# A change to a kernel

A Trainium2 kernel in raw Bass for eight cores. Each change is traced through the code before it is run; then its result is given, and at the end why.

## The inputs

From the reference program:

~~~python
kernel_name = 'mk_seq_preln_d1_jaxref_1024_676e24'
def setup_inputs(seed: int = 0):
    np.random.seed(seed)
    _w = jnp.asarray
    def _L0_attn_setup():
        import jax, jax.numpy as jnp
        import numpy as np
        key = jax.random.key(seed)
        k1, k2, k3 = jax.random.split(key, 3)
        B, S, D, N = (2, 2048, 1024, 16)
        H = D // N
        x = jax.random.normal(k1, (B, S, D), dtype=jnp.float32)
        W_qkv = jax.random.normal(k2, (N, D, 3 * H), dtype=jnp.float32) / np.sqrt(D).astype(np.float32)
        W_out = jax.random.normal(k3, (N, H, D), dtype=jnp.float32) / np.sqrt(D).astype(np.float32)
        return {'x': x, 'W_qkv': W_qkv, 'W_out': W_out}
    _L0_attn_in = _L0_attn_setup()
    def _L0_ffn_setup():
        import jax, jax.numpy as jnp
        import numpy as np
        B, S, D = (4, 2048, 1024)
        N_EXPERTS, EXPERT_SIZE = (16, 256)
        WIDTH = N_EXPERTS * EXPERT_SIZE
        key = jax.random.key(seed)
        k_x, k_w1, k_w2, k_g = jax.random.split(key, 4)
        x = jax.random.normal(k_x, (B, S, D), dtype=jnp.float32)
        w1 = jax.random.normal(k_w1, (D, WIDTH), dtype=jnp.float32) / np.sqrt(D).astype(np.float32)
        b1 = jnp.zeros((WIDTH,), dtype=jnp.float32)
        w2 = jax.random.normal(k_w2, (WIDTH, D), dtype=jnp.float32) / np.sqrt(WIDTH).astype(np.float32)
        b2 = jnp.zeros((D,), dtype=jnp.float32)
        return {'x': x, 'w1': w1, 'b1': b1, 'w2': w2, 'b2': b2}
    _L0_ffn_in = _L0_ffn_setup()
    _d = {
        "L0_attn_x": _L0_attn_in["x"],
        "L0_attn_W_qkv": _L0_attn_in["W_qkv"],
        "L0_attn_W_out": _L0_attn_in["W_out"],
        "L0_ffn_w1": _L0_ffn_in["w1"],
        "L0_ffn_b1": _L0_ffn_in["b1"],
        "L0_ffn_w2": _L0_ffn_in["w2"],
        "L0_ffn_b2": _L0_ffn_in["b2"],
    }
    _x0 = _d["L0_attn_x"]
    _d["L0_attn_x"] = jax.random.normal(jax.random.fold_in(jax.random.key(seed), 1), (8, 2048, 1024), dtype=_x0.dtype)
    del _x0
    return _d
~~~

## The kernel

This version passes the check below.

~~~python
import numpy as np
from contextlib import ExitStack
import concourse.bass as bass
import concourse.mybir as mybir
from concourse.bass_utils import run_bass_kernel_spmd
F32 = mybir.dt.float32
BF16 = mybir.dt.bfloat16
AF = mybir.ActivationFunctionType
ALU = mybir.AluOpType
AP = bass.AP
S = 2048
D = 1024
NH = 16
HD = 64
NPAIR = NH // 2
TC = 16
DC = 8
W1N = 4096
NWW = 32
TF = 512
NG = S // TF
EPS = 1e-5
MASKBIG = 3e38
STEPS = [(qb, j) for qb in range(4) for j in range(4 * qb + 4)]
NST = len(STEPS)
NSTEP = NPAIR * NST
FILL = [8 if j == 0 else 0 if j == 4 * qb + 3 else 1 for qb, j in STEPS]
def step_cols(n):
    pair, si = divmod(n, NST)
    qb, j = STEPS[si]
    qlo = max(128 * j, 512 * qb)
    return pair, qb, j, qlo, 512 * (qb + 1) - qlo, qlo - 512 * qb
def is_last(n):
    qb, j = STEPS[n % NST]
    return j == 4 * qb + 3
def is_diag(n):
    qb, j = STEPS[n % NST]
    return j >= 4 * qb
def diags(n):
    return 16 * (n // NST) + sum(is_diag(i) for i in range(n % NST))
def build_program():
    nc = bass.Bass("TRN2", target_bir_lowering=False)
    x_d = nc.dram_tensor("x", [S, D], F32, kind="ExternalInput")
    wqk_d = nc.dram_tensor("wqk", [NPAIR, 128, DC * 256], F32, kind="ExternalInput")
    wv_d = nc.dram_tensor("wv", [128, DC * D], F32, kind="ExternalInput")
    wout_d = nc.dram_tensor("wout", [NH, HD, D], F32, kind="ExternalInput")
    w1_d = nc.dram_tensor("w1", [D, W1N], F32, kind="ExternalInput")
    b1_d = nc.dram_tensor("b1", [128, NWW], F32, kind="ExternalInput")
    w2_d = nc.dram_tensor("w2", [W1N, D], F32, kind="ExternalInput")
    b2_d = nc.dram_tensor("b2", [1, D], F32, kind="ExternalInput")
    identf_d = nc.dram_tensor("identf", [128, 128], F32, kind="ExternalInput")
    maskd_d = nc.dram_tensor("maskd", [128, 128], F32, kind="ExternalInput")
    y_d = nc.dram_tensor("y", [S, D], F32, kind="ExternalOutput")
    w1b_d = nc.dram_tensor("w1b", [8, 128, DC * 512], BF16, kind="Internal")
    w2b_d = nc.dram_tensor("w2b", [128, NWW * D], BF16, kind="Internal")
    with ExitStack() as ctx:
        def sb(name, shape, dt):
            return ctx.enter_context(nc.sbuf_tensor(name, shape, dt))
        def sem(name):
            return ctx.enter_context(nc.semaphore(name))
        x_sb = sb("x_sb", [128, TC, D], F32)
        lnf_sb = sb("lnf_sb", [128, DC, S], BF16)
        wstage = sb("wstage", [128, 8, 1024], BF16)
        identb = sb("identb_sb", [128, 128], BF16)
        maskd = sb("maskd_sb", [128, 128], BF16)
        b1c_sb = sb("b1c_sb", [128, NWW], F32)
        ones_sb = sb("ones_sb", [128, 128], BF16)
        WB_sb = sb("WB_sb", [128, D], F32)
        WBp_sb = sb("WBp_sb", [128, NPAIR, HD], F32)
        with nc.sbuf_tensor("lntm_sb", [128, 4, D], BF16) as lntm_sb:
            pass
        osc_sb = sb("osc_sb", [128, 2, 1024], F32)
        bst_sb = sb("bst_sb", [128, 2, 12], F32)
        bag_sb = sb("bag_sb", [128, 16, 2], F32)
        rsd_sb = sb("rsd_sb", [128, 16, 2], F32)
        cst_sb = sb("cst_sb", [128, 1], F32)
        actx = ExitStack()
        def asb(name, shape, dt):
            return actx.enter_context(nc.sbuf_tensor(name, shape, dt))
        v_all = asb("v_all", [128, TC, NPAIR, 192], BF16)
        qpair = asb("qpair", [128, 2, S], BF16)
        kpair = asb("kpair", [128, 2, S], BF16)
        p_sb = asb("p_sb", [128, 3, 1024], BF16)
        rec_sb = asb("rec_sb", [128, 512], F32)
        t_sb = asb("t_sb", [128, TC, 128], BF16)
        actx.close()
        w2hi_sb = sb("w2hi_sb", [128, 16, D], BF16)
        h1_sb = sb("h1_sb", [128, NWW, TF], BF16)
        lnf2_sb = sb("lnf2_sb", [128, 2, DC, TF], BF16)
        arena = ctx.enter_context(nc.psum_tensor([128, 8, 512], F32))
        AR = 8 * 512
        def bankap(b, n=512, row0=0, rows=128):
            return AP(arena, row0 * AR + b * 512, [[AR, rows], [1, n]])
        def w2ap(ww, col):
            if ww < 16:
                return AP(lnf_sb, ww * D + col, [[16 * D, 128], [1, 512]])
            return AP(w2hi_sb, (ww - 16) * D + col, [[16 * D, 128], [1, 512]])
        def slotap(s, dims):
            return AP(wstage, s * 1024, [[8 * 1024, 128]] + dims)
        x_in = [sem(f"x_in{i}") for i in range(4)]
        cst_in, mask_in, b1_in = sem("cst_in"), sem("mask_in"), sem("b1_in")
        wout_in = [sem(f"wout_in{i}") for i in range(4)]
        wv_in = [sem(f"wv_in{i}") for i in range(8)]
        wqk_in = [sem(f"wqk_in{i}") for i in range(4)]
        w1_cast, w2_cast = sem("w1_cast"), sem("w2_cast")
        w1b_in = [sem(f"w1b_in{i}") for i in range(2)]
        w2b_in = [sem(f"w2b_in{i}") for i in range(4)]
        b2_in, y_out = sem("b2_in"), sem("y_out")
        pe_wb, pe_tp, pe_v, pe_qk = sem("pe_wb"), sem("pe_tp"), sem("pe_v"), sem("pe_qk")
        pe_s, pe_pv = sem("pe_s"), sem("pe_pv")
        pe_f1, pe_f2 = sem("pe_f1"), sem("pe_f2")
        act_sd, act_lnf, act_v = sem("act_sd"), sem("act_lnf"), sem("act_v")
        act_p, act_rec = sem("act_p"), sem("act_rec")
        dve_init, dve_wb, dve_st = sem("dve_init"), sem("dve_wb"), sem("dve_st")
        dve_rstd, dve_ln, dve_qk = sem("dve_rstd"), sem("dve_ln"), sem("dve_qk")
        dve_oc, dve_t, dve_mask = sem("dve_oc"), sem("dve_t"), sem("dve_mask")
        dve_h1, dve_y = sem("dve_h1"), sem("dve_y")
        pool_b2, pool_ones = sem("pool_b2"), sem("pool_ones")
        def sync(e):
            for q in range(4):
                if q > 0:
                    e.wait_ge(x_in[q - 1], 16)
                e.dma_start(
                    AP(x_sb, q * 4 * D, [[TC * D, 128], [D, 4], [1, D]]),
                    AP(x_d, q * 4 * 128 * D, [[D, 128], [128 * D, 4], [1, D]]),
                ).then_inc(x_in[q], 16)
            e.dma_start(b1c_sb[:, :], b1_d.ap()).then_inc(b1_in, 16)
            def w1_load(n):
                e.dma_start(
                    slotap(4 * (n % 2), [[1, DC * 512]]),
                    AP(w1b_d, (n % 8) * 128 * DC * 512, [[DC * 512, 128], [1, DC * 512]]),
                ).then_inc(w1b_in[n % 2], 16)
            e.wait_ge(w1_cast, 16 * 8)
            for n in range(2):
                e.wait_ge(pe_qk, 48 + 16 * n)
                w1_load(n)
            e.wait_ge(w2_cast, 16 * 8)
            for i in range(4):
                if i == 2:
                    e.wait_ge(pe_pv, NSTEP)
                buf = lnf_sb if i < 2 else w2hi_sb
                e.dma_start(
                    AP(buf, (i % 2) * 8 * D, [[16 * D, 128], [1, 8 * D]]),
                    AP(w2b_d, i * 8 * D, [[NWW * D, 128], [1, 8 * D]]),
                ).then_inc(w2b_in[i], 16)
            for g in range(NG):
                for n in range(8 * g + 2, min(8 * g + 10, 8 * NG)):
                    e.wait_ge(pe_f1, 4 * (n - 2) + 4)
                    w1_load(n)
                for i in range(8 * g, 8 * g + 8):
                    e.wait_ge(dve_y, i + 1)
                    e.dma_start(
                        AP(y_d, (i // 2) * 128 * D + 512 * (i % 2), [[D, 128], [1, 512]]),
                        x_sb[:, i // 2, 512 * (i % 2):512 * (i % 2) + 512],
                    ).then_inc(y_out, 16)
            e.wait_ge(b1_in, 16)
            for i in range(4):
                e.wait_ge(x_in[i], 16)
                e.wait_ge(w2b_in[i], 16)
            for i in range(2):
                e.wait_ge(w1b_in[i], 16 * 16)
            e.wait_ge(y_out, 16 * 8 * NG)
        def gpsimd(e):
            e.dma_start(identb[:, :], identf_d.ap()).then_inc(cst_in, 16)
            e.dma_start(maskd[:, :], maskd_d.ap()).then_inc(mask_in, 16)
            for k in range(4):
                if k == 0:
                    e.wait_ge(x_in[0], 16)
                e.dma_start(
                    slotap(2 * k, [[1024, 2], [1, 1024]]),
                    AP(wout_d, k * 256 * D, [[D, 128], [128 * D, 2], [1, D]]),
                ).then_inc(wout_in[k], 16)
            for dc in range(DC):
                e.wait_ge(pe_wb, dc // 2 + 1)
                e.dma_start(
                    slotap(dc, [[1, D]]), AP(wv_d, dc * D, [[DC * D, 128], [1, D]])
                ).then_inc(wv_in[dc], 16)
            e.memset(
                AP(v_all, 64, [[TC * NPAIR * 192, 128], [192, TC * NPAIR], [1, 64]]), 1.0
            ).then_inc(pool_ones)
            e.wait_ge(dve_wb, 1)
            e.dma_start(WB_sb[:, :], AP(b2_d, 0, [[0, 128], [1, D]])).then_inc(b2_in, 16)
            for n in range(NPAIR):
                if n == 0:
                    e.wait_ge(pe_v, TC)
                if n >= 4:
                    e.wait_ge(pe_qk, 8 * (n - 4) + 8)
                e.dma_start(
                    slotap(2 * (n % 4), [[1, DC * 256]]),
                    AP(wqk_d, n * 128 * DC * 256, [[DC * 256, 128], [1, DC * 256]]),
                ).then_inc(wqk_in[n % 4], 16)
                if n >= 4:
                    for k in range(2 * n - 8, 2 * n - 6):
                        e.dma_start(
                            AP(w1b_d, k * 128 * DC * 512, [[DC * 512, 128], [512, DC], [1, 512]]),
                            AP(w1_d, 512 * k, [[W1N, 128], [128 * W1N, DC], [1, 512]]),
                        ).then_inc(w1_cast, 16)
                        e.dma_start(
                            AP(w2b_d, 4 * k * D, [[NWW * D, 128], [D, 4], [1, D]]),
                            AP(w2_d, 4 * k * 128 * D, [[D, 128], [128 * D, 4], [1, D]]),
                        ).then_inc(w2_cast, 16)
            e.wait_ge(b2_in, 16)
            for c in range(TC):
                e.wait_ge(dve_ln, TC + c + 1)
                e.tensor_add(x_sb[:, c, :], x_sb[:, c, :], WB_sb[:, :]).then_inc(pool_b2)
            e.wait_ge(cst_in, 16)
            e.wait_ge(mask_in, 16)
            e.wait_ge(w1_cast, 16 * 8)
            e.wait_ge(w2_cast, 16 * 8)
            for i in range(4):
                e.wait_ge(wout_in[i], 16)
            for i in range(8):
                e.wait_ge(wv_in[i], 16)
            for i in range(4):
                e.wait_ge(wqk_in[i], 32)
        def tensor(e):
            def transposes(buf, bank):
                for dc in range(DC):
                    mm = e.matmul(
                        AP(arena, bank * 512 + dc * 128, [[AR, 128], [1, 128]]),
                        lntm_sb[:, buf, dc * 128:(dc + 1) * 128], identb[:, :],
                        start=True, stop=True, skip_group_check=True)
                mm.then_inc(pe_tp)
            def v_chunk(c):
                e.wait_ge(act_lnf, c + 1)
                if c == 1:
                    e.wait_ge(dve_wb, 1)
                if c >= 2:
                    e.wait_ge(act_v, c - 1)
                for h in range(2):
                    for dc in range(DC):
                        if c == 0 and h == 0:
                            e.wait_ge(wv_in[dc], 16)
                        mm = e.matmul(
                            bankap(4 + 2 * (c % 2) + h),
                            lnf_sb[:, dc, c * 128:(c + 1) * 128],
                            wstage[:, dc, h * 512:(h + 1) * 512],
                            start=(dc == 0), stop=(dc == DC - 1),
                            skip_group_check=True)
                mm.then_inc(pe_v)
            def qk(pair, m):
                ch, dc = divmod(m, DC)
                g, isk, done = ch // 2, ch % 2, 8 * pair + ch
                if m == 0:
                    e.wait_ge(wqk_in[pair % 4], 16 * (pair // 4 + 1))
                if dc == 0 and done >= 2:
                    e.wait_ge(dve_qk, done - 1)
                mm = e.matmul(
                    bankap(6 + isk),
                    AP(wstage, (pair % 4) * 2048 + dc * 256 + isk * 128,
                       [[8 * 1024, 128], [1, 128]]),
                    lnf_sb[:, dc, g * 512:(g + 1) * 512],
                    start=(dc == 0), stop=(dc == DC - 1), skip_group_check=True)
                if dc == DC - 1:
                    mm.then_inc(pe_qk)
            def score(n):
                pair, qb, j, qlo, w, off = step_cols(n)
                pr, bank = pair % 2, 2 * (n % 2)
                if j == 0:
                    e.wait_ge(dve_qk, 8 * pair + 2 * qb + 2)
                for h in range(2):
                    mm = e.matmul(
                        AP(arena, (bank + h) * 512 + off, [[AR, 128], [1, w]]),
                        kpair[h * 64:(h + 1) * 64, pr, j * 128:(j + 1) * 128],
                        qpair[h * 64:(h + 1) * 64, pr, qlo:qlo + w],
                        start=True, stop=True, skip_group_check=True)
                mm.then_inc(pe_s)
            def pv(n):
                pair, qb, j, _, w, off = step_cols(n)
                if is_diag(n):
                    e.wait_ge(dve_mask, diags(n + 1))
                for h in range(2):
                    mm = e.matmul(
                        AP(arena, (4 + h) * 512 + off, [[AR, 128], [1, w]]),
                        v_all[:, j, pair, 64 * h:64 * h + 128],
                        AP(p_sb, (n % 3) * 1024 + h * 512, [[3 * 1024, 128], [1, w]]),
                        start=(j == 0), stop=(j == 4 * qb + 3), skip_group_check=True)
                mm.then_inc(pe_pv)
            e.wait_ge(dve_init, 1)
            for kc in range(DC):
                if kc % 2 == 0:
                    e.wait_ge(wout_in[kc // 2], 16)
                for h in range(2):
                    mm = e.matmul(
                        bankap(6 + h), ones_sb[:, 0:128],
                        wstage[:, kc, h * 512:(h + 1) * 512],
                        start=(kc == 0), stop=(kc == DC - 1), skip_group_check=True)
                if kc % 2 == 1:
                    mm.then_inc(pe_wb)
            e.wait_ge(cst_in, 16)
            for c in range(TC):
                e.wait_ge(dve_ln, c + 1)
                if c >= 2:
                    e.wait_ge(act_lnf, c - 1)
                transposes(c % 4, 2 * (c % 2))
                if c >= 2:
                    v_chunk(c - 2)
            v_chunk(TC - 2)
            v_chunk(TC - 1)
            e.wait_ge(act_lnf, TC)
            e.wait_ge(act_v, TC)
            for m in range(64):
                qk(0, m)
            score(0)
            score(1)
            e.wait_ge(pool_ones, 1)
            for n in range(NSTEP):
                pair, qb, j, _, _, _ = step_cols(n)
                m = sum(FILL[:n % NST])
                fill = range(m, m + FILL[n % NST]) if pair + 1 < NPAIR else ()
                e.wait_ge(act_p, n + 1)
                if n + 2 < NSTEP:
                    score(n + 2)
                if j == 0:
                    for m in fill:
                        qk(pair + 1, m)
                    if n > 0:
                        e.wait_ge(dve_oc, 2 * (4 * pair + qb))
                pv(n)
                if j > 0:
                    for m in fill:
                        qk(pair + 1, m)
            e.wait_ge(dve_oc, 8 * NPAIR)
            for t in range(4):
                e.wait_ge(dve_ln, TC + t + 1)
                if t >= 2:
                    e.wait_ge(act_lnf, TC + t - 1)
                transposes(t, 4 + 2 * (t % 2))
            for g in range(NG):
                e.wait_ge(act_lnf, TC + 4 * g + 4)
                for ww in range(NWW):
                    n = NWW * g + ww
                    if ww % 4 == 0:
                        e.wait_ge(w1b_in[(n // 4) % 2], 16 * (n // 8 + 1))
                    if n >= 4:
                        e.wait_ge(dve_h1, n - 3)
                    for dc in range(DC):
                        mm = e.matmul(
                            bankap(ww % 4, TF),
                            AP(wstage, 4 * ((n // 4) % 2) * 1024 + dc * 512 + (ww % 4) * 128,
                               [[8 * 1024, 128], [1, 128]]),
                            lnf2_sb[:, g % 2, dc, :],
                            start=(dc == 0), stop=(dc == DC - 1), skip_group_check=True)
                    mm.then_inc(pe_f1)
                    if g + 1 < NG and ww in (16, 18, 20, 22):
                        t = (ww - 16) // 2
                        e.wait_ge(dve_ln, TC + 4 * (g + 1) + t + 1)
                        if t > 0:
                            e.wait_ge(act_lnf, TC + 4 * (g + 1) + t)
                        transposes(t, 4)
                for i in range(8 * g, 8 * g + 8):
                    c2, dh = (i // 2) % 4, i % 2
                    if i >= 2:
                        e.wait_ge(dve_y, i - 1)
                    for ww in range(NWW):
                        if i == 0 and ww % 8 == 0:
                            e.wait_ge(w2b_in[ww // 8], 16)
                        if i == 8 * g and ww >= 28:
                            e.wait_ge(dve_h1, NWW * g + ww + 1)
                        mm = e.matmul(
                            bankap(6 + dh), h1_sb[:, ww, 128 * c2:128 * c2 + 128],
                            w2ap(ww, 512 * dh),
                            start=(ww == 0), stop=(ww == NWW - 1), skip_group_check=True)
                    mm.then_inc(pe_f2)
        def scalar(e):
            def std(k, i0):
                e.wait_ge(dve_st, 4 * k + 4)
                e.activation(
                    AP(rsd_sb, i0 * 2, [[32, 128], [2, 4]]),
                    AP(bag_sb, i0 * 2 + 1, [[32, 128], [2, 4]]),
                    AF.Sqrt, bias=cst_sb[:, 0:1]).then_inc(act_sd)
            def lnf_evict(idx, dst, bank):
                e.wait_ge(pe_tp, idx + 1)
                e.activation(
                    dst, AP(arena, bank * 512, [[AR, 128], [128, 8], [1, 128]]),
                    AF.Identity).then_inc(act_lnf)
            def v_evict(c):
                e.wait_ge(pe_v, c + 1)
                e.activation(
                    AP(v_all, c * NPAIR * 192,
                       [[TC * NPAIR * 192, 128], [192, NPAIR], [128, 2], [1, HD]]),
                    AP(arena, (4 + 2 * (c % 2)) * 512,
                       [[AR, 128], [128, NPAIR], [64, 2], [1, HD]]),
                    AF.Identity).then_inc(act_v)
            e.wait_ge(dve_init, 2)
            std(0, 0)
            for c in range(TC):
                if c % 4 == 0 and c < 12:
                    std(c // 4 + 1, c + 4)
                lnf_evict(c, lnf_sb[:, :, c * 128:c * 128 + 128], 2 * (c % 2))
                if c >= 2:
                    v_evict(c - 2)
            v_evict(TC - 2)
            v_evict(TC - 1)
            def reciprocal(ep):
                e.wait_ge(dve_oc, 2 * ep + 2)
                if ep >= 1:
                    e.wait_ge(dve_t, ep)
                e.activation(rec_sb[0:64, :], osc_sb[64:128, ep % 2, 0:512], AF.Ln)
                e.activation(rec_sb[64:128, :], osc_sb[0:64, ep % 2, 512:1024], AF.Ln)
                e.drain()
                e.activation(rec_sb[:, :], rec_sb[:, :], AF.Exp, scale=-1.0).then_inc(act_rec)
            ep = 0
            for n in range(NSTEP):
                _, _, _, _, w, off = step_cols(n)
                e.wait_ge(pe_s, n + 1)
                if n >= 3:
                    e.wait_ge(pe_pv, n - 2)
                e.activation(
                    AP(p_sb, (n % 3) * 1024, [[3 * 1024, 128], [512, 2], [1, w]]),
                    AP(arena, 2 * (n % 2) * 512 + off, [[AR, 128], [512, 2], [1, w]]),
                    AF.Exp, scale=0.125).then_inc(act_p)
                if n >= 3 and is_last(n - 3):
                    reciprocal(ep)
                    ep += 1
            reciprocal(ep)
            for g in range(NG):
                std(4 + g, 4 * (g % 2))
                for t in range(4):
                    lnf_evict(
                        TC + 4 * g + t, lnf2_sb[:, g % 2, :, t * 128:t * 128 + 128],
                        4 + 2 * (t % 2) if g == 0 else 4)
        def vector(e):
            def stats(src, idx):
                pb = idx % 2
                e.drain()
                e.bn_stats(bst_sb[:, pb, 0:6], x_sb[:, src, 0:512])
                e.bn_stats(bst_sb[:, pb, 6:12], x_sb[:, src, 512:1024])
                e.drain()
                e.bn_aggr(bag_sb[:, idx, :], bst_sb[:, pb, :]).then_inc(dve_st)
            def rstd(k, i0):
                e.drain()
                e.wait_ge(act_sd, k + 1)
                e.reciprocal(
                    AP(rsd_sb, i0 * 2 + 1, [[32, 128], [2, 4]]),
                    AP(rsd_sb, i0 * 2, [[32, 128], [2, 4]])).then_inc(dve_rstd)
            def normalize(k, src, idx, buf, used):
                if used > 0:
                    e.wait_ge(pe_tp, used)
                e.drain()
                e.wait_ge(dve_rstd, k + 1)
                e.tensor_scalar(
                    lntm_sb[:, buf, :], x_sb[:, src, :],
                    bag_sb[:, idx, 0:1], rsd_sb[:, idx, 1:2],
                    op0=ALU.subtract, op1=ALU.mult).then_inc(dve_ln)
            def qk_evict(pair, ch):
                dst = kpair if ch % 2 else qpair
                g = ch // 2
                e.wait_ge(pe_qk, 8 * pair + ch + 1)
                e.tensor_copy(
                    dst[:, pair % 2, g * 512:(g + 1) * 512], bankap(6 + ch % 2)
                ).then_inc(dve_qk)
            def mask(n):
                e.wait_ge(act_p, n + 1)
                p = AP(p_sb, (n % 3) * 1024, [[3 * 1024, 128], [512, 2], [1, 128]])
                e.tensor_tensor(
                    p, p, AP(maskd, 0, [[128, 128], [0, 2], [1, 128]]), op=ALU.min
                ).then_inc(dve_mask)
            def o_copy(n):
                pair, qb, _, _, _, _ = step_cols(n)
                ep = 4 * pair + qb
                e.wait_ge(pe_pv, n + 1)
                for h in range(2):
                    e.tensor_copy(
                        osc_sb[:, ep % 2, h * 512:(h + 1) * 512], bankap(4 + h)
                    ).then_inc(dve_oc)
            def o_finish(ep):
                pair, qb = divmod(ep, 4)
                e.wait_ge(act_rec, ep + 1)
                e.tensor_mul(
                    AP(rec_sb, 0, [[512, 128], [32, 16], [1, 32]]),
                    AP(rec_sb, 0, [[512, 128], [32, 16], [1, 32]]),
                    AP(WBp_sb, pair * HD + 16 * qb, [[NPAIR * HD, 128], [1, 16], [0, 32]]))
                e.drain()
                for h in range(2):
                    for par in range(2):
                        e.tensor_mul(
                            AP(t_sb, par * 64 * TC * 128 + h * 64 + 16 * qb,
                               [[TC * 128, 64], [128, TC], [1, 16]]),
                            AP(osc_sb, h * 64 * 2048 + (ep % 2) * 1024 + h * 512 + par,
                               [[2048, 64], [2, TC], [32, 16]]),
                            AP(rec_sb, h * 64 * 512 + par, [[512, 64], [2, TC], [32, 16]]))
                e.drain()
                xs = AP(x_sb, 128 * pair + 16 * qb, [[TC * D, 128], [D, TC], [64, 2], [1, 16]])
                e.tensor_add(
                    xs, xs,
                    AP(t_sb, 16 * qb, [[TC * 128, 128], [128, TC], [64, 2], [1, 16]]),
                ).then_inc(dve_t)
            e.memset(ones_sb[:, :], 1.0).then_inc(dve_init)
            e.memset(cst_sb[:, 0:1], EPS).then_inc(dve_init)
            e.wait_ge(pe_wb, 4)
            e.tensor_copy(
                WBp_sb[0:64, :, :], AP(arena, 6 * 512, [[AR, 64], [128, NPAIR], [1, HD]]))
            e.tensor_copy(
                WBp_sb[64:128, :, :],
                AP(arena, 64 * AR + 6 * 512 + 64, [[AR, 64], [128, NPAIR], [1, HD]])
            ).then_inc(dve_wb)
            for q in range(5):
                if q < 4:
                    e.wait_ge(x_in[q], 16)
                    for c in range(4 * q, 4 * q + 4):
                        stats(c, c)
                    rstd(q, 4 * q)
                if q > 0:
                    for c in range(4 * q - 4, 4 * q):
                        normalize(q - 1, c, c, c % 4, c - 3)
            for ch in range(8):
                qk_evict(0, ch)
            ep = 0
            e.wait_ge(mask_in, 16)
            for n in range(NSTEP):
                pair, si = divmod(n, NST)
                if is_diag(n):
                    mask(n)
                if n >= 4 and is_last(n - 4):
                    o_finish(ep)
                    ep += 1
                if pair + 1 < NPAIR:
                    for ch in range(sum(FILL[:si]) // DC, sum(FILL[:si + 1]) // DC):
                        qk_evict(pair + 1, ch)
                if is_last(n):
                    o_copy(n)
            e.drain()
            o_finish(ep)
            for t in range(4):
                stats(t, t)
            rstd(4, 0)
            for t in range(4):
                normalize(4, t, t, t, TC)
            e.wait_ge(b1_in, 16)
            for g in range(NG):
                i0 = 4 * ((g + 1) % 2)
                for ww in range(NWW):
                    e.wait_ge(pe_f1, NWW * g + ww + 1)
                    e.tensor_scalar(
                        h1_sb[:, ww, :], bankap(ww % 4, TF), b1c_sb[:, ww:ww + 1], 0.0,
                        op0=ALU.add, op1=ALU.max).then_inc(dve_h1)
                    if g + 1 < NG:
                        if ww in (1, 3, 5, 7):
                            t = ww // 2
                            stats(4 * (g + 1) + t, i0 + t)
                        if ww == 9:
                            rstd(5 + g, i0)
                        if ww in (11, 12, 13, 14):
                            t = ww - 11
                            normalize(5 + g, 4 * (g + 1) + t, i0 + t, t, TC + 4 * g + 4)
                for i in range(8 * g, 8 * g + 8):
                    c, dh = i // 2, i % 2
                    e.wait_ge(pe_f2, i + 1)
                    if dh == 0:
                        e.wait_ge(pool_b2, c + 1)
                    e.tensor_add(
                        x_sb[:, c, 512 * dh:512 * dh + 512], bankap(6 + dh),
                        x_sb[:, c, 512 * dh:512 * dh + 512]).then_inc(dve_y)
        with nc.Block() as block:
            block.sync(sync)
            block.gpsimd(gpsimd)
            block.tensor(tensor)
            block.vector(vector)
            block.scalar(scalar)
    return nc
def kernel(L0_attn_x, L0_attn_W_qkv, L0_attn_W_out, L0_ffn_w1, L0_ffn_b1,
           L0_ffn_w2, L0_ffn_b2):
    x = np.ascontiguousarray(np.asarray(L0_attn_x, dtype=np.float32))
    wqkv = np.ascontiguousarray(np.asarray(L0_attn_W_qkv, dtype=np.float32))
    wqk = np.ascontiguousarray(
        wqkv[:, :, :128].reshape(NPAIR, 2, DC, 128, 2, HD).transpose(0, 3, 2, 4, 1, 5)
    ).reshape(NPAIR, 128, DC * 256)
    wv = np.ascontiguousarray(
        wqkv[:, :, 128:].reshape(NH, DC, 128, HD).transpose(2, 1, 0, 3)
    ).reshape(128, DC * D)
    wout = np.ascontiguousarray(np.asarray(L0_attn_W_out, dtype=np.float32))
    w1 = np.ascontiguousarray(np.asarray(L0_ffn_w1, dtype=np.float32))
    b1 = np.ascontiguousarray(np.asarray(L0_ffn_b1, dtype=np.float32).reshape(NWW, 128).T)
    w2 = np.ascontiguousarray(np.asarray(L0_ffn_w2, dtype=np.float32))
    b2 = np.ascontiguousarray(np.asarray(L0_ffn_b2, dtype=np.float32)).reshape(1, -1)
    identf = np.eye(128, dtype=np.float32)
    maskd = np.triu(np.full((128, 128), MASKBIG, dtype=np.float32))
    nc = build_program()
    in_maps = []
    for b in range(8):
        in_maps.append({
            "x": np.ascontiguousarray(x[b]),
            "wqk": wqk, "wv": wv, "wout": wout, "w1": w1, "b1": b1,
            "w2": w2, "b2": b2, "identf": identf, "maskd": maskd,
        })
    res = run_bass_kernel_spmd(nc, in_maps, core_ids=list(range(8)))
    out = np.stack([np.asarray(r["y"]) for r in res.results], axis=0)
    return out
~~~

## The check

Each version is built for the chip and then run in the instruction-level simulator with its race detector on. The run must end, and the outputs must be finite and agree with the reference within bounds. A version can fail by a data race, a semaphore race, a deadlock, NaN or inf, wrong values, a read of memory that it has not written, or a refusal by the build. The simulator fills memory that was never written with NaN and refuses most reads of bytes that still belong to an earlier tile. The race detector takes semaphore waits and drains, with what follows from them, as order. Queue order serves between TensorE's matmuls and transposes, except in the row-tile case below; on another engine it does not order a compute instruction's write after an earlier compute instruction's read, whatever the distance. It also counts as data races, when nothing orders them, two engines on one PSUM bank and 32-partition quadrant, reads included; two matmuls from different row tiles of one tiling mode into one bank and quadrant; and two Pool instructions in which different Q7 cores both read or both write the same 16 partitions, the cores being counted from each operand's start partition. A wait on an engine's compute instruction covers its earlier compute instructions. Most reads of SBUF or PSUM bytes last written under another tensor's name are refused, padding included.

## Change 1, to the kernel above

~~~diff
--- before.py
+++ after.py
@@ -24,7 +24,13 @@
 STEPS = [(qb, j) for qb in range(4) for j in range(4 * qb + 4)]
 NST = len(STEPS)
 NSTEP = NPAIR * NST
-FILL = [8 if j == 0 else 0 if j == 4 * qb + 3 else 1 for qb, j in STEPS]
+FILL = (
+    [8, 0, 0, 0]
+    + [6, 1, 1, 0, 0, 1, 1, 1]
+    + [5, 1, 1, 1, 1, 1, 1, 1, 1, 0, 0, 1]
+    + [7, 2, 2, 2, 2, 0, 0, 2, 2, 2, 2, 2, 2, 2, 2, 0]
+)
+NP = 4
 def step_cols(n):
     pair, si = divmod(n, NST)
     qb, j = STEPS[si]
@@ -80,8 +86,8 @@
         v_all = asb("v_all", [128, TC, NPAIR, 192], BF16)
         qpair = asb("qpair", [128, 2, S], BF16)
         kpair = asb("kpair", [128, 2, S], BF16)
-        p_sb = asb("p_sb", [128, 3, 1024], BF16)
-        rec_sb = asb("rec_sb", [128, 512], F32)
+        p_sb = asb("p_sb", [128, NP, 1024], BF16)
+        rec_sb = asb("rec_sb", [128, 2, 512], F32)
         t_sb = asb("t_sb", [128, TC, 128], BF16)
         actx.close()
         w2hi_sb = sb("w2hi_sb", [128, 16, D], BF16)
@@ -108,6 +114,7 @@
         b2_in, y_out = sem("b2_in"), sem("y_out")
         pe_wb, pe_tp, pe_v, pe_qk = sem("pe_wb"), sem("pe_tp"), sem("pe_v"), sem("pe_qk")
         pe_s, pe_pv = sem("pe_s"), sem("pe_pv")
+        pe_qkh, pe_pvh = sem("pe_qkh"), sem("pe_pvh")
         pe_f1, pe_f2 = sem("pe_f1"), sem("pe_f2")
         act_sd, act_lnf, act_v = sem("act_sd"), sem("act_lnf"), sem("act_v")
         act_p, act_rec = sem("act_p"), sem("act_rec")
@@ -132,7 +139,7 @@
                 ).then_inc(w1b_in[n % 2], 16)
             e.wait_ge(w1_cast, 16 * 8)
             for n in range(2):
-                e.wait_ge(pe_qk, 48 + 16 * n)
+                e.wait_ge(pe_qk, 24 + 8 * n)
                 w1_load(n)
             e.wait_ge(w2_cast, 16 * 8)
             for i in range(4):
@@ -184,7 +191,7 @@
                 if n == 0:
                     e.wait_ge(pe_v, TC)
                 if n >= 4:
-                    e.wait_ge(pe_qk, 8 * (n - 4) + 8)
+                    e.wait_ge(pe_qk, 4 * (n - 4) + 4)
                 e.dma_start(
                     slotap(2 * (n % 4), [[1, DC * 256]]),
                     AP(wqk_d, n * 128 * DC * 256, [[DC * 256, 128], [1, DC * 256]]),
@@ -239,20 +246,24 @@
                             skip_group_check=True)
                 mm.then_inc(pe_v)
             def qk(pair, m):
-                ch, dc = divmod(m, DC)
-                g, isk, done = ch // 2, ch % 2, 8 * pair + ch
+                g, turn, dc = m // 16, m // 8 % 2, m % 8
                 if m == 0:
                     e.wait_ge(wqk_in[pair % 4], 16 * (pair // 4 + 1))
-                if dc == 0 and done >= 2:
-                    e.wait_ge(dve_qk, done - 1)
-                mm = e.matmul(
-                    bankap(6 + isk),
-                    AP(wstage, (pair % 4) * 2048 + dc * 256 + isk * 128,
-                       [[8 * 1024, 128], [1, 128]]),
-                    lnf_sb[:, dc, g * 512:(g + 1) * 512],
-                    start=(dc == 0), stop=(dc == DC - 1), skip_group_check=True)
+                if dc == 0 and turn == 0 and pair + g > 0:
+                    e.wait_ge(dve_qk, 8 * pair + 2 * g)
+                if dc == 0 and turn == 1:
+                    e.wait_ge(pe_qkh, 4 * pair + g + 1)
+                for isk in range(2):
+                    r = 64 * (isk ^ turn)
+                    mm = e.matmul(
+                        bankap(6 + isk),
+                        AP(wstage, r * 8192 + (pair % 4) * 2048 + dc * 256 + isk * 128,
+                           [[8 * 1024, 64], [1, 128]]),
+                        lnf_sb[r:r + 64, dc, g * 512:(g + 1) * 512],
+                        start=(dc == 0 and turn == 0), stop=(dc == DC - 1 and turn == 1),
+                        skip_group_check=True)
                 if dc == DC - 1:
-                    mm.then_inc(pe_qk)
+                    mm.then_inc(pe_qk if turn else pe_qkh)
             def score(n):
                 pair, qb, j, qlo, w, off = step_cols(n)
                 pr, bank = pair % 2, 2 * (n % 2)
@@ -265,17 +276,25 @@
                         qpair[h * 64:(h + 1) * 64, pr, qlo:qlo + w],
                         start=True, stop=True, skip_group_check=True)
                 mm.then_inc(pe_s)
-            def pv(n):
+            def pv(n, k):
                 pair, qb, j, _, w, off = step_cols(n)
-                if is_diag(n):
-                    e.wait_ge(dve_mask, diags(n + 1))
+                turn = k ^ (n & 1)
+                if k == 0:
+                    e.wait_ge(act_p, n + 1)
+                    if is_diag(n):
+                        e.wait_ge(dve_mask, diags(n + 1))
+                else:
+                    e.wait_ge(pe_pvh, n + 1)
                 for h in range(2):
+                    r = 64 * (h ^ turn)
                     mm = e.matmul(
                         AP(arena, (4 + h) * 512 + off, [[AR, 128], [1, w]]),
-                        v_all[:, j, pair, 64 * h:64 * h + 128],
-                        AP(p_sb, (n % 3) * 1024 + h * 512, [[3 * 1024, 128], [1, w]]),
-                        start=(j == 0), stop=(j == 4 * qb + 3), skip_group_check=True)
-                mm.then_inc(pe_pv)
+                        v_all[r:r + 64, j, pair, 64 * h:64 * h + 128],
+                        AP(p_sb, r * NP * 1024 + (n % NP) * 1024 + h * 512,
+                           [[NP * 1024, 64], [1, w]]),
+                        start=(j == 0 and k == 0), stop=(j == 4 * qb + 3 and k == 1),
+                        skip_group_check=True)
+                mm.then_inc(pe_pv if k else pe_pvh)
             e.wait_ge(dve_init, 1)
             for kc in range(DC):
                 if kc % 2 == 0:
@@ -303,23 +322,28 @@
                 qk(0, m)
             score(0)
             score(1)
+            e.wait_ge(act_p, 1)
+            score(2)
             e.wait_ge(pool_ones, 1)
             for n in range(NSTEP):
                 pair, qb, j, _, _, _ = step_cols(n)
                 m = sum(FILL[:n % NST])
-                fill = range(m, m + FILL[n % NST]) if pair + 1 < NPAIR else ()
-                e.wait_ge(act_p, n + 1)
-                if n + 2 < NSTEP:
-                    score(n + 2)
+                fill = list(range(m, m + FILL[n % NST])) if pair + 1 < NPAIR else []
+                if j > 0:
+                    pv(n, 0)
+                if n + 3 < NSTEP:
+                    e.wait_ge(act_p, n + 2)
+                    score(n + 3)
                 if j == 0:
-                    for m in fill:
+                    for m in fill[:-1]:
                         qk(pair + 1, m)
+                    fill = fill[-1:]
                     if n > 0:
                         e.wait_ge(dve_oc, 2 * (4 * pair + qb))
-                pv(n)
-                if j > 0:
-                    for m in fill:
-                        qk(pair + 1, m)
+                    pv(n, 0)
+                for m in fill:
+                    qk(pair + 1, m)
+                pv(n, 1)
             e.wait_ge(dve_oc, 8 * NPAIR)
             for t in range(4):
                 e.wait_ge(dve_ln, TC + t + 1)
@@ -394,23 +418,24 @@
             v_evict(TC - 1)
             def reciprocal(ep):
                 e.wait_ge(dve_oc, 2 * ep + 2)
-                if ep >= 1:
-                    e.wait_ge(dve_t, ep)
-                e.activation(rec_sb[0:64, :], osc_sb[64:128, ep % 2, 0:512], AF.Ln)
-                e.activation(rec_sb[64:128, :], osc_sb[0:64, ep % 2, 512:1024], AF.Ln)
+                if ep >= 2:
+                    e.wait_ge(dve_t, ep - 1)
+                rec = rec_sb[:, ep % 2, :]
+                e.activation(rec_sb[0:64, ep % 2, :], osc_sb[64:128, ep % 2, 0:512], AF.Ln)
+                e.activation(rec_sb[64:128, ep % 2, :], osc_sb[0:64, ep % 2, 512:1024], AF.Ln)
                 e.drain()
-                e.activation(rec_sb[:, :], rec_sb[:, :], AF.Exp, scale=-1.0).then_inc(act_rec)
+                e.activation(rec, rec, AF.Exp, scale=-1.0).then_inc(act_rec)
             ep = 0
             for n in range(NSTEP):
                 _, _, _, _, w, off = step_cols(n)
                 e.wait_ge(pe_s, n + 1)
-                if n >= 3:
-                    e.wait_ge(pe_pv, n - 2)
+                if n >= NP:
+                    e.wait_ge(pe_pv, n - NP + 1)
                 e.activation(
-                    AP(p_sb, (n % 3) * 1024, [[3 * 1024, 128], [512, 2], [1, w]]),
+                    AP(p_sb, (n % NP) * 1024, [[NP * 1024, 128], [512, 2], [1, w]]),
                     AP(arena, 2 * (n % 2) * 512 + off, [[AR, 128], [512, 2], [1, w]]),
                     AF.Exp, scale=0.125).then_inc(act_p)
-                if n >= 3 and is_last(n - 3):
+                if n >= 4 and is_last(n - 4):
                     reciprocal(ep)
                     ep += 1
             reciprocal(ep)
@@ -443,16 +468,15 @@
                     lntm_sb[:, buf, :], x_sb[:, src, :],
                     bag_sb[:, idx, 0:1], rsd_sb[:, idx, 1:2],
                     op0=ALU.subtract, op1=ALU.mult).then_inc(dve_ln)
-            def qk_evict(pair, ch):
-                dst = kpair if ch % 2 else qpair
-                g = ch // 2
-                e.wait_ge(pe_qk, 8 * pair + ch + 1)
-                e.tensor_copy(
-                    dst[:, pair % 2, g * 512:(g + 1) * 512], bankap(6 + ch % 2)
-                ).then_inc(dve_qk)
+            def qk_evict(pair, g):
+                e.wait_ge(pe_qk, 4 * pair + g + 1)
+                for isk, dst in enumerate((qpair, kpair)):
+                    e.tensor_copy(
+                        dst[:, pair % 2, g * 512:(g + 1) * 512], bankap(6 + isk)
+                    ).then_inc(dve_qk)
             def mask(n):
                 e.wait_ge(act_p, n + 1)
-                p = AP(p_sb, (n % 3) * 1024, [[3 * 1024, 128], [512, 2], [1, 128]])
+                p = AP(p_sb, (n % NP) * 1024, [[NP * 1024, 128], [512, 2], [1, 128]])
                 e.tensor_tensor(
                     p, p, AP(maskd, 0, [[128, 128], [0, 2], [1, 128]]), op=ALU.min
                 ).then_inc(dve_mask)
@@ -464,28 +488,33 @@
                     e.tensor_copy(
                         osc_sb[:, ep % 2, h * 512:(h + 1) * 512], bankap(4 + h)
                     ).then_inc(dve_oc)
-            def o_finish(ep):
+            def o_finish(ep, part):
                 pair, qb = divmod(ep, 4)
-                e.wait_ge(act_rec, ep + 1)
-                e.tensor_mul(
-                    AP(rec_sb, 0, [[512, 128], [32, 16], [1, 32]]),
-                    AP(rec_sb, 0, [[512, 128], [32, 16], [1, 32]]),
-                    AP(WBp_sb, pair * HD + 16 * qb, [[NPAIR * HD, 128], [1, 16], [0, 32]]))
-                e.drain()
-                for h in range(2):
-                    for par in range(2):
-                        e.tensor_mul(
-                            AP(t_sb, par * 64 * TC * 128 + h * 64 + 16 * qb,
-                               [[TC * 128, 64], [128, TC], [1, 16]]),
-                            AP(osc_sb, h * 64 * 2048 + (ep % 2) * 1024 + h * 512 + par,
-                               [[2048, 64], [2, TC], [32, 16]]),
-                            AP(rec_sb, h * 64 * 512 + par, [[512, 64], [2, TC], [32, 16]]))
-                e.drain()
-                xs = AP(x_sb, 128 * pair + 16 * qb, [[TC * D, 128], [D, TC], [64, 2], [1, 16]])
-                e.tensor_add(
-                    xs, xs,
-                    AP(t_sb, 16 * qb, [[TC * 128, 128], [128, TC], [64, 2], [1, 16]]),
-                ).then_inc(dve_t)
+                rb = 512 * (ep % 2)
+                if part == 0:
+                    e.wait_ge(act_rec, ep + 1)
+                    e.tensor_mul(
+                        AP(rec_sb, rb, [[1024, 128], [32, 16], [1, 32]]),
+                        AP(rec_sb, rb, [[1024, 128], [32, 16], [1, 32]]),
+                        AP(WBp_sb, pair * HD + 16 * qb, [[NPAIR * HD, 128], [1, 16], [0, 32]]))
+                elif part < 5:
+                    h, par = divmod(part - 1, 2)
+                    if part == 1:
+                        e.drain()
+                    e.tensor_mul(
+                        AP(t_sb, par * 64 * TC * 128 + h * 64 + 16 * qb,
+                           [[TC * 128, 64], [128, TC], [1, 16]]),
+                        AP(osc_sb, h * 64 * 2048 + (ep % 2) * 1024 + h * 512 + par,
+                           [[2048, 64], [2, TC], [32, 16]]),
+                        AP(rec_sb, h * 64 * 1024 + rb + par, [[1024, 64], [2, TC], [32, 16]]))
+                else:
+                    e.drain()
+                    xs = AP(x_sb, 128 * pair + 16 * qb,
+                            [[TC * D, 128], [D, TC], [64, 2], [1, 16]])
+                    e.tensor_add(
+                        xs, xs,
+                        AP(t_sb, 16 * qb, [[TC * 128, 128], [128, TC], [64, 2], [1, 16]]),
+                    ).then_inc(dve_t)
             e.memset(ones_sb[:, :], 1.0).then_inc(dve_init)
             e.memset(cst_sb[:, 0:1], EPS).then_inc(dve_init)
             e.wait_ge(pe_wb, 4)
@@ -504,24 +533,23 @@
                 if q > 0:
                     for c in range(4 * q - 4, 4 * q):
                         normalize(q - 1, c, c, c % 4, c - 3)
-            for ch in range(8):
-                qk_evict(0, ch)
-            ep = 0
+            for g in range(4):
+                qk_evict(0, g)
             e.wait_ge(mask_in, 16)
-            for n in range(NSTEP):
-                pair, si = divmod(n, NST)
-                if is_diag(n):
-                    mask(n)
-                if n >= 4 and is_last(n - 4):
-                    o_finish(ep)
-                    ep += 1
-                if pair + 1 < NPAIR:
-                    for ch in range(sum(FILL[:si]) // DC, sum(FILL[:si + 1]) // DC):
-                        qk_evict(pair + 1, ch)
-                if is_last(n):
+            for n in range(NSTEP + 10):
+                if n < NSTEP:
+                    pair, si = divmod(n, NST)
+                    if is_diag(n):
+                        mask(n)
+                    if pair + 1 < NPAIR:
+                        for g in range(sum(FILL[:si]) // 16, sum(FILL[:si + 1]) // 16):
+                            qk_evict(pair + 1, g)
+                for part in range(5, -1, -1):
+                    last = n - 5 - part
+                    if 0 <= last < NSTEP and is_last(last):
+                        o_finish(4 * (last // NST) + STEPS[last % NST][0], part)
+                if n < NSTEP and is_last(n):
                     o_copy(n)
-            e.drain()
-            o_finish(ep)
             for t in range(4):
                 stats(t, t)
             rstd(4, 0)
~~~

### Trace

1. The diff in order.
- `FILL` becomes a hand-written list and `NP = 4` is added.
- `p_sb` goes to 4 slots and `rec_sb` to 2.
- Semaphores `pe_qkh` and `pe_pvh` are new.
- The sync and gpsimd waits on `pe_qk` are halved.
- `qk` splits K into 64-row halves on banks 6 and 7.
- `pv` splits likewise on banks 4 and 5, with a half index `k`.
- The PE loop runs scores three ahead.
- `reciprocal` uses `rec_sb[:, ep % 2]` and runs after `is_last(n - 4)`.
- `qk_evict` takes a group and copies both banks.
- `o_finish` is cut into parts 0..5, spread over DVE trips, with the loop run to `NSTEP + 10`.

2. `FILL`: the pieces have 4, 8, 12 and 16 entries. Their sums are 8, 6+5=11, 5+8+1=14 and 7+8+16=31, so 64 in total. Running totals are 8 after si 3; 14, 15, 16, 16, 16, 17, 18, 19; 24, 25..32, 32, 32, 33; 40, 42, 44, 46, 48, 48, 48, 50..64, 64. Groups end at si 6, 20, 28 and 38. All 64 parts of every pair are issued.

3. Space and aliases. The attention set is 49152+8192+8192+8192+4096+4096 = 81920 bytes. The FFN set over the same base is 32768+32768+16384 = 81920, so the peak is unchanged. `lnf2_sb` buffer 0 now lies on `p_sb`, and buffer 1 on `rec_sb` and `t_sb`. ACT writes buffer 0 after `pe_tp`, which follows all `pv` on PE and `dve_ln` 17 and up. `dve_ln` follows the last `o_finish` and its act_rec wait. Both overlays are ordered.

4. `qk` row tiles. Can rows 0 and rows 64 meet in bank 6? Turn 0 sends q from r=0 to bank 6 and k from r=64 to bank 7. Turn 1 swaps them and first waits `pe_qkh` for `4 * pair + g + 1`; turn 0 raises it once per group, on its last matmul (dc 7, isk 1). A wait on that instruction covers the earlier ones. The next group waits `dve_qk` for 8*pair+2g, both copies of the group before, and these waited `pe_qk`. No pair of different row tiles is left open in a bank.

5. `qk` values. Turn 0 sums one half of the rows over all eight dc, and turn 1 the other half. `start` is set only at dc 0 of turn 0, so the bank's written-bits survive to turn 1. The Trainium skill's PSUM page has a matmul without first_mm add where the bit is set. `r * 8192` is r rows of `wstage`, stride 8192; operands start at partition 0 or 64 with 64 rows. This is legal and complete.

6. Halved thresholds. `pe_qk` now rises 4 per pair. Sync waits 24 (pairs 0..5) for slots 0..3, last used by pairs 4 and 5, and 32 for slots 4..7. Sync's `lnf_sb` loads come after 32, hence after all `qk` reads. gpsimd waits 4*(n-4)+4, which is pair n-4 finished. These match the old meaning.

7. `pv` row tiles. For even n, k=0 has h0 from r=0 into bank 4 and h1 from r=64 into bank 5; k=1 swaps after `pe_pvh >= n+1`. For odd n, k=0 has turn 1: h0 from r=64 into bank 4, the same row tile that k=1 of n-1 used there. Queue order serves between those. Then k=1 of odd n returns to r=0 behind its own `pe_pvh` wait, which covers everything earlier. Blocks begin at si 0, 4, 12 and 24 and behind `dve_oc`. `start` is on j=0, k=0, whose w is 512. Both key halves are summed.

8. Scores three ahead. `score(n+3)` uses the banks of step n+1, and the wait `act_p >= n+2` says ACT has read them. `score(2)` reuses banks 0 and 1 after act_p 1. Does `score` of the next pair find its keys? At si 37 it needs `dve_qk` 8(pair+1)+2, given at si 6. Its qb 1 needs group 1, copied at si 20. The last score is issued at n=316.
`qk_evict(pair+1)` overwrites the slot read by scores of pair-1. Those stand before this pair's `qk` on PE, so `pe_qk` covers them.

9. `p_sb` slots. ACT at n≥4 waits `pe_pv >= n-3`, the end of `pv(n-4, 1)`. `pv(n, 0)` has waited act_p n+1 and, on the diagonal, `dve_mask`. That also puts `mask(n)` after `mask(n-4)` through PE and ACT, rather than by DVE order. The stride `NP * 1024` agrees in writer, mask and reader.

10. Deadlock? PE at n needs `mask(n)`. DVE issues it first in trip n, after `o_copy(n-1)`, which needs only `pv(n-1, 1)`. Evictions of trip n need fill issued after `pv(n, 0)`, and the mask precedes them. `qk` m=16 falls at si 9 (copy at 6), m=32 at si 23 (copy at 20), m=48 at si 31 (copy at 28). m=0 needs the previous trips' copies, done by si 38. None looks forward.
For the boundary 39: ACT runs `reciprocal` after step 43, needing `o_copy(39)`; DVE asks `act_rec` in trip 44. Step 43 needs `pe_pv` 40 and score 43, issued in PE trip 40. Those close without a cycle.

11. `rec_sb` and `osc_sb` reuse. `reciprocal(ep)` waits `dve_t >= ep-1`, which is part 5 of ep-2. Last steps are 3, 11, 23, 39, 43, 51, ...; two blocks apart the least gap is 12 (39 to 51). Part 5 of 39 is at trip 49, so it precedes ACT's need after step 55, and its `e.drain()` precedes `o_copy(51)` overwriting the same `osc_sb` half. ACT's Ln reads of that half were waited for by `act_rec` in part 0. The DVE write-after-read is closed by a drain.

12. Parts that overlap. With 39 and 43, trip 48 runs part 4 of the first and then part 0 of the second, on different `rec_sb` halves. Trip 49 runs part 5 of the first, then part 1 of the second, which drains and writes `t_sb` columns 0..15 and 64..79 against the first's 48..63 and 112..127. Part 0 to part 1 and part 4 to part 5 each have a drain. These are disjoint and ordered.

13. The removed final drain stood between `o_copy` and the reads of `osc_sb`. The last block ends at 319; part 0 is at 324, part 1 at 325 with its drain, part 5 at 329, the last trip of `range(NSTEP + 10)`. `stats` opens with a drain before reading `x_sb`. ACT does 31 reciprocals in its loop (the last at n=307) and one after. Nothing is lost.

14. Forecast: no step found a fault. The riskiest new access is the swap of row tiles inside banks 4 to 7; `e.wait_ge(pe_pvh, n + 1)` and `e.wait_ge(pe_qkh, 4 * pair + g + 1)` close it. A pass is expected, with the residue of doubt on the dense WAR chains of DVE.

Verdict before the run: it passes the check (chance of passing: 90 in 100).

### Result

The version passed the check. It also gave the right result on a Trainium2 chip.

## Why change 1 passed

A near version deadlocked:

~~~text
DeadlockException: Deadlock detected!
simulate(): machine quiescent with 5 timeline(s) still parked — deadlock:
  Core 0: ACT waits for DVE, DVE waits for ACT.
  Core 0: ACT is stuck at I-9002 (EventSemaphore, just before kernel.py:423): dve_t (Sem155) is 3 and must be >= 4. DVE I-7657 (TensorTensor, kernel.py:512) would add 1, but comes 8 instructions after I-7649, where DVE is stuck; 28 more instructions would add to it.
  Core 0: DVE is stuck at I-7649 (EventSemaphore, just before kernel.py:479): act_p (Sem146) is 48 and must be >= 49. ACT I-9009 (Activation, kernel.py:433) would add 1, but comes 7 instructions after I-9002, where ACT is stuck; 271 more instructions would add to it.
[cut]
~~~

From that version to this one:

~~~diff
--- before.py
+++ after.py
@@ -88,5 +88,5 @@
         kpair = asb("kpair", [128, 2, S], BF16)
         p_sb = asb("p_sb", [128, NP, 1024], BF16)
-        rec_sb = asb("rec_sb", [128, 512], F32)
+        rec_sb = asb("rec_sb", [128, 2, 512], F32)
         t_sb = asb("t_sb", [128, TC, 128], BF16)
         actx.close()
@@ -419,10 +419,11 @@
             def reciprocal(ep):
                 e.wait_ge(dve_oc, 2 * ep + 2)
-                if ep >= 1:
-                    e.wait_ge(dve_t, ep)
-                e.activation(rec_sb[0:64, :], osc_sb[64:128, ep % 2, 0:512], AF.Ln)
-                e.activation(rec_sb[64:128, :], osc_sb[0:64, ep % 2, 512:1024], AF.Ln)
+                if ep >= 2:
+                    e.wait_ge(dve_t, ep - 1)
+                rec = rec_sb[:, ep % 2, :]
+                e.activation(rec_sb[0:64, ep % 2, :], osc_sb[64:128, ep % 2, 0:512], AF.Ln)
+                e.activation(rec_sb[64:128, ep % 2, :], osc_sb[0:64, ep % 2, 512:1024], AF.Ln)
                 e.drain()
-                e.activation(rec_sb[:, :], rec_sb[:, :], AF.Exp, scale=-1.0).then_inc(act_rec)
+                e.activation(rec, rec, AF.Exp, scale=-1.0).then_inc(act_rec)
             ep = 0
             for n in range(NSTEP):
@@ -490,9 +491,10 @@
             def o_finish(ep, part):
                 pair, qb = divmod(ep, 4)
+                rb = 512 * (ep % 2)
                 if part == 0:
                     e.wait_ge(act_rec, ep + 1)
                     e.tensor_mul(
-                        AP(rec_sb, 0, [[512, 128], [32, 16], [1, 32]]),
-                        AP(rec_sb, 0, [[512, 128], [32, 16], [1, 32]]),
+                        AP(rec_sb, rb, [[1024, 128], [32, 16], [1, 32]]),
+                        AP(rec_sb, rb, [[1024, 128], [32, 16], [1, 32]]),
                         AP(WBp_sb, pair * HD + 16 * qb, [[NPAIR * HD, 128], [1, 16], [0, 32]]))
                 elif part < 5:
@@ -505,5 +507,5 @@
                         AP(osc_sb, h * 64 * 2048 + (ep % 2) * 1024 + h * 512 + par,
                            [[2048, 64], [2, TC], [32, 16]]),
-                        AP(rec_sb, h * 64 * 512 + par, [[512, 64], [2, TC], [32, 16]]))
+                        AP(rec_sb, h * 64 * 1024 + rb + par, [[1024, 64], [2, TC], [32, 16]]))
                 else:
                     e.drain()
~~~

The tightest place is a pair boundary, where steps 39 and 43 are the last steps of blocks 3 and 4. `o_finish` is now spread over trips: part 5 of block 3, which raises `dve_t` to 4, runs in DVE trip 49. ACT calls `reciprocal(4)` right after the activation of step 47, with `act_p` at 48.

The near version had one `rec_sb` and waited `e.wait_ge(dve_t, ep)`, that is 4. The message shows `dve_t` at 3 needing 4, and DVE stuck on `act_p` 48 needing 49. By the code that is `mask(48)`, step 48 being diagonal (qb 1, j 4), which precedes trip 49. Each engine waits for an increment standing behind the other's wait.

Here `e.wait_ge(dve_t, ep - 1)` asks for 3, raised in trip 33 by block 2 (last step 23). The second half of `rec_sb` makes the weaker wait sound, since only block ep-2 used that half. The tightest case becomes `reciprocal(5)`, after step 55, against trip 49.

In the passing kernel before the change the same wait was safe: the whole `o_finish(3)` ran in trip 43, behind `mask(43)` at `act_p` 44, while `reciprocal(4)` came after step 46.

The deciding rule, from code and message: a wait must not need an increment queued behind a wait on its own engine's later work.

The trace in hindsight. Step 11 decided it: "the least gap is 12 (39 to 51)", with part 5 of 39 at trip 49 and ACT's need after step 55. Step 10 covers only the reciprocal after step 43; the one after step 47, where the near version stuck, is closed by the general argument of step 11. The recounts hold: 64 parts, 81920 bytes, copies at si 6, 20, 28 and 38, 31 reciprocals in the loop, part 5 of 319 in trip 329. One detail of step 12 is false: part 1 has h 0 and par 0, so in trip 49 it writes only `t_sb` columns 0..15; columns 64..79 come with parts 3 and 4 in trips 51 and 52. The conclusion of that step, that the accesses are disjoint and ordered, stands. The pass also settles, for the checker, the doubt in step 14 about the DVE write-after-read chains; the row-tile order in banks 4 to 7 gave no fault there, and the chip run gave the right result.

To carry over. When a consumer's work is spread over later loop trips, recompute, at the shortest gap between blocks, in which trip its releasing increment falls, and compare it with the point where the other engine waits. Check that the buffer has enough slots for the wait to name a block old enough.
